# A change to a kernel

A Trainium2 kernel in raw Bass. Each change is traced through the code before it is run; then its result is given, and at the end why.

## The inputs

The reference program's inputs, by name, type and shape:

~~~text
x: float32 [32, 56, 128]
ctx_1024: float32 [32, 1500, 128]
L0_attn_Wq: float32 [128, 128]
L0_attn_Wk: float32 [128, 128]
L0_attn_Wv: float32 [128, 128]
L0_attn_Wa: float32 [128, 16]
L0_attn_Wg: float32 [128, 128]
L0_attn_Wo: float32 [128, 128]
L0_attn_A_log: float32 [16]
L0_attn_dt_bias: float32 [16]
L0_attn_rms_w: float32 [8]
L0_xattn_Wq: float32 [128, 128]
L0_xattn_bq: float32 [128]
L0_xattn_Wk: float32 [128, 128]
L0_xattn_bk: float32 [128]
L0_xattn_Wv: float32 [128, 128]
L0_xattn_bv: float32 [128]
L0_ffn_Wr: float32 [8, 128]
L0_ffn_Wg: float32 [8, 512, 128]
L0_ffn_Wu: float32 [8, 512, 128]
L0_ffn_Wd: float32 [8, 128, 512]
L1_attn_wq: float32 [128, 128]
L1_attn_wk: float32 [128, 128]
L1_attn_wv: float32 [128, 128]
L1_attn_wo: float32 [128, 128]
L1_xattn_Wq: float32 [128, 128]
L1_xattn_bq: float32 [128]
L1_xattn_Wk: float32 [128, 128]
L1_xattn_bk: float32 [128]
L1_xattn_Wv: float32 [128, 128]
L1_xattn_bv: float32 [128]
L1_xattn_Wo: float32 [128, 128]
L1_xattn_bo: float32 [128]
L1_ffn_router_w: float32 [128, 8]
L1_ffn_w1: float32 [8, 128, 512]
L1_ffn_b1: float32 [8, 512]
L1_ffn_w2: float32 [8, 512, 128]
L1_ffn_b2: float32 [8, 128]
L1_ffn_sw1: float32 [128, 512]
L1_ffn_sb1: float32 [512]
L1_ffn_sw2: float32 [512, 128]
L1_ffn_sb2: float32 [128]
~~~

## The kernel

This version passes the check below. Parts that the changes do not touch are left out, as marked.

~~~python
from contextlib import ExitStack
import numpy as np
import concourse.bass as bass
from concourse import mybir
F32 = mybir.dt.float32
F32R = mybir.dt.float32r
ALU = mybir.AluOpType
ACT = mybir.ActivationFunctionType
AX_X = mybir.AxisListType.X
B, L, D = 32, 56, 128
NT = B * L
S = 1500
H, DH = 16, 8
G, HG = 4, 4
# ... lines 15 to 17 left out
ST, SW = 12, S // 12
SB = 500
# ... lines 20 to 75 left out
    def inc(self, instruction):
        instruction.then_inc(self.sem, 1)
    def wait(self, engine, slot, k=None):
        k = self.per if k is None else k
        engine.wait_ge(self.sem, slot * self.per + (self.CREDIT * self.per + k))
def give(engine, *flows):
    for f in flows:
        engine.sem_inc(f.sem, f.CREDIT * f.per)
def rolled(engine, n, slot, lag=None, slot2=None):
# ... lines 85 to 106 left out
def normalize(g, tag):
    nc = g.nc
    with ExitStack() as ctx:
        sem = lambda n: g.semaphore(f"{tag}_{n}")
        sq = ctx.enter_context(nc.sbuf_tensor(f"{tag}_sq", [128, NT], F32))
        sd = ctx.enter_context(nc.sbuf_tensor(f"{tag}_sd", [128, NT], F32))
        mean_done, centred, squared, var_done, logged, rooted, normed = (
            sem(n) for n in ("mean", "centred", "squared", "var", "logged", "rooted", "normed"))
# ... lines 115 to 123 left out
        def _(act):
            for c in range(CH):
                act.wait_ge(centred, c + 1)
                nc.scalar.activation(chunk(sq, c), chunk(g.xn, c), ACT.Square).then_inc(squared, 1)
            for c in range(CH):
                act.wait_ge(var_done, c + 1)
                nc.scalar.activation(chunk(sd, c), g.bank(4 + c)[:, 0:CW], ACT.Ln, bias=g.eps_ln[:, 0:1]).then_inc(logged, 1)
# ... lines 131 to 133 left out
        def _(dve):
            for c in range(CH):
                dve.wait_ge(mean_done, c + 1)
                nc.vector.tensor_tensor(chunk(g.xn, c), chunk(g.xt, c), g.bank(c)[:, 0:CW], ALU.subtract).then_inc(centred, 1)
            for c in range(CH):
                dve.wait_ge(rooted, c + 1)
                nc.vector.tensor_tensor(chunk(g.xn, c), chunk(g.xn, c), chunk(sd, c), ALU.mult).then_inc(normed, 1)
            dve.wait_ge(normed, CH)
# ... lines 142 to 165 left out
def retention(g):
    nc, c_ = g.nc, g.c
    with ExitStack() as ctx:
        sem = lambda n: g.semaphore(f"ret_{n}")
# ... lines 170 to 180 left out
        with nc.Block() as block:
            @block.tensor
            def _(pe):
# ... lines 184 to 187 left out
                for c in range(CH):
# ... lines 189 to 191 left out
                    nc.tensor.matmul(g.bank(1)[:, 0:CW], g.w["Wk"][:], chunk(g.xn, c), start=True, stop=True).then_inc(projected, 1)
# ... lines 193 to 197 left out
            def _(act):
# ... lines 199 to 203 left out
                nc.scalar.activation(t1[:], t1[:], ACT.Ln, bias=1.0).then_inc(s_step, 1)
# ... lines 205 to 208 left out
                nc.scalar.activation(decay[:], t1[:], ACT.Ln, bias=g.eps_alpha[:, 0:1]).then_inc(s_step, 1)
                for c in range(CH):
# ... lines 211 to 214 left out
                    nc.scalar.copy(chunk(xk[:, 0, :], c), chunk(g.xn, c)).then_inc(copied, 1)
# ... lines 216 to 218 left out
            def _(dve):
                dve.wait_ge(a_done, 1)
                z_in = g.bank(7)[:, 0:PAIRS * H].rearrange("p (a h) -> p a h", h=H)
                nc.vector.tensor_tensor(t0[:], z_in, spread(g.w["dt_bias"][:], 1, PAIRS), ALU.add).then_inc(v_step, 1)
                dve.wait_ge(s_step, 4)
                nc.vector.scalar_tensor_tensor(out=t0[:], in0=t0[:], scalar=0.0, in1=t1[:], op0=ALU.max, op1=ALU.add).then_inc(v_step, 1)
# ... lines 225 to 227 left out
                for c in range(CH):
# ... lines 229 to 232 left out
                    nc.vector.reciprocal(r, r).then_inc(inv, 1)
# ... lines 234 to 240 left out
        vs = [sb(f"vs{u}", [128, D]) for u in range(2)]
# ... lines 242 to 245 left out
        parted, spreadq, dmade, v_out, v_copied, d_out, exped, masked, scored, weighed, pved, own, reduced = (
            flow(n) for n in ("parted", "spreadq", "dmade", "v_out", "v_copied", "d_out", "exped", "masked", "scored",
                              "weighed", "pved", "own", "reduced"))
        with nc.Block() as block:
# ... lines 250 to 260 left out
            def _(pe):
                give(pe, v_out, d_out, scored, pved)
                def slot(p, u, h):
                    parted.wait(pe, p)
                    v_copied.wait(pe, p - 1)
# ... lines 266 to 269 left out
                    exped.wait(pe, p - 1)
                    for k in range(2):
                        mm = nc.tensor.matmul(g.ps[:, 2 + k, 0:CW], c_["after"], dm[u][:, 8 * k:8 * k + 8, :], start=True, stop=True)
# ... lines 273 to 280 left out
                def lag(p, u, h):
                    weighed.wait(pe, p)
                    v_copied.wait(pe, p)
                    own.wait(pe, p - 1)
# ... lines 285 to 293 left out
            def _(act):
                give(act, v_copied, exped)
                def slot(p, u, h):
                    v_out.wait(act, p)
# ... lines 298 to 304 left out
            def _(dve):
# ... lines 306 to 312 left out
                def slot2(p, u, h):
                    exped.wait(dve, p)
# ... lines 315 to 320 left out
                def lag(p, u, h):
# ... lines 322 to 325 left out
                    own.wait(dve, p)
# ... lines 327 to 333 left out
        with nc.Block() as block:
            @block.tensor
            def _(pe):
                for c in range(CH):
                    nc.tensor.matmul(g.bank(c)[:, 0:CW], g.w["Wg"][:], chunk(g.xn, c), start=True, stop=True).then_inc(gate_out, 1)
                for c in range(CH):
                    pe.wait_ge(squared2, c + 1)
                    nc.tensor.matmul(g.bank(4 + c)[:, 0:CW], c_["head_mean"], chunk(sq1, c), start=True, stop=True).then_inc(meaned, 1)
# ... lines 342 to 345 left out
            def _(act):
# ... lines 347 to 351 left out
                for c in range(CH):
                    act.wait_ge(meaned, c + 1)
                    nc.scalar.activation(chunk(sq2, c), g.bank(4 + c)[:, 0:CW], ACT.Ln, bias=g.eps_rms[:, 0:1]).then_inc(logged2, 1)
# ... lines 355 to 357 left out
            def _(dve):
# ... lines 359 to 365 left out
                for c in range(CH):
                    dve.wait_ge(projected2, c + 1)
                    nc.vector.tensor_tensor(chunk(g.xt, c), chunk(g.xt, c), g.bank(c)[:, 0:CW], ALU.add).then_inc(added, 1)
                dve.wait_ge(added, CH)
def project_back(g, tag, weight, source, bias=None):
# ... lines 371 to 389 left out
def context_attention(g):
    nc, c_ = g.nc, g.c
    scale = 1.0 / float(np.float32(D) ** 0.5)
    with ExitStack() as ctx:
        sem = lambda n: g.semaphore(f"ctx_{n}")
# ... lines 395 to 398 left out
        q_out, q_done, k_out, k_done = sem("q_out"), sem("q_done"), sem("k_out"), sem("k_done")
        with nc.Block() as block:
            @block.tensor
            def _(pe):
                for c in range(CH):
                    nc.tensor.matmul(g.bank(c)[:, 0:CW], g.w["XWq"][:], chunk(g.xn, c), start=True, stop=True).then_inc(q_out, 1)
# ... lines 405 to 408 left out
            def _(dve):
                for c in range(CH):
                    dve.wait_ge(q_out, c + 1)
                    nc.vector.tensor_scalar(chunk(qq[:, 0, :], c), g.bank(c)[:, 0:CW], g.w["Xbq"][:, 0:1], None, ALU.add).then_inc(q_done, 1)
                dve.wait_ge(q_done, CH)
            @block.scalar
            def _(act):
                for c in range(CH):
                    act.wait_ge(k_out, c + 1)
                    nc.scalar.copy(chunk(qq[:, 1, :], c), g.bank(4 + c)[:, 0:CW]).then_inc(k_done, 1)
                act.wait_ge(k_done, CH)
        cx = [[sb(f"cx{u}{k}", [SW, ST, D]) for k in range(2)] for u in range(2)]
        ct = [sb(f"ct{k}", [128, 3, SB]) for k in range(2)]
# ... lines 422 to 426 left out
        parted, turned, c_copied, scored, peaked, exped, divided, p_turned, p_copied, pved, z_copied = (
            flow(n, k) for n, k in (("parted", 1), ("turned", 6), ("c_copied", 6), ("scored", 1), ("peaked", 3), ("exped", 1),
                                    ("divided", 2), ("p_turned", 3), ("p_copied", 3), ("pved", 1), ("z_copied", 1)))
        with nc.Block() as block:
# ... lines 431 to 440 left out
            def _(pe):
# ... lines 442 to 467 left out
                def slot2(p, u, h):
                    parted.wait(pe, p)
                    c_copied.wait(pe, p)
                    exped.wait(pe, p - 1)
# ... lines 472 to 480 left out
            def _(act):
# ... lines 482 to 487 left out
                def slot2(p, u, h):
                    peaked.wait(act, p)
                    p_turned.wait(act, p - 2)
                    exped.inc(nc.scalar.activation(pr[u][:].rearrange("p (n s) -> p n s", n=3), g.ps[:, 4:7, 0:SB], ACT.Exp,
                                                   bias=small[:, u, 2:3], scale=scale, accum_out=small[:, u, 3:4]))
                rolled(act, PAIRS, slot, None, slot2)
            @block.vector
            def _(dve):
# ... lines 496 to 499 left out
                def lag(p, u, h):
                    exped.wait(dve, p)
# ... lines 502 to 512 left out
                def slot2(p, u, h):
                    scored.wait(dve, p)
                    exped.wait(dve, p - 2)
                    c = g.bank(6)[:, SB + 4:SB + 5]
                    peaked.inc(nc.vector.tensor_reduce(small[:, u, 0:1], g.ps[:, 4:7, 0:SB], mybir.AxisListType.XY, ALU.max))
                    peaked.wait(dve, p, 1)
                    peaked.inc(nc.vector.tensor_tensor(small[:, u, 1:2], small[:, u, 0:1], c, ALU.add))
                    peaked.wait(dve, p, 2)
# ... lines 521 to 524 left out
def choose(g, tag, router, capacity=None):
    nc, c_ = g.nc, g.c
    with ExitStack() as ctx:
        sem = lambda n: g.semaphore(f"{tag}_{n}")
# ... lines 529 to 531 left out
        logits_out, centred, exped, stepped, counted, ready, weights_out, copied, kept = (
            sem(n) for n in ("logits_out", "centred", "exped", "stepped", "counted", "ready", "weights_out", "copied", "kept"))
# ... lines 534 to 536 left out
        with nc.Block() as block:
# ... lines 538 to 553 left out
            def _(act):
                act.wait_ge(centred, 1)
                nc.scalar.activation(sc[:], tmp[:], ACT.Exp).then_inc(exped, 1)
                act.wait_ge(weights_out, 1)
                for k in range(4):
                    n = min(4, TT - 4 * k) * 128
                    nc.scalar.copy(g.ct[:, k * 512:k * 512 + n], g.bank(5 + k if k < 3 else 0)[0:E, 0:n]).then_inc(copied, 1)
                act.wait_ge(copied, 4)
            @block.sync
            def _(sp):
                sp.wait_ge(copied, 4)
                sp.dma_start(g.ct_dram, g.ct[:]).then_inc(kept, 16)
                sp.wait_ge(kept, 16)
            @block.vector
            def _(dve):
# ... lines 569 to 577 left out
                dve.wait_ge(exped, 1)
# ... lines 579 to 620 left out
def experts_relu(g):
    nc, c_ = g.nc, g.c
    UN = CH * FT
    with ExitStack() as ctx:
        sem = lambda n: g.semaphore(f"ffn_{n}")
# ... lines 626 to 636 left out
        with nc.Block() as block:
            @block.sync
            def _(sp):
                def slot(e, u, h):
# ... lines 641 to 643 left out
                    sp.dma_start(wd[u][:].rearrange("p (f d) -> p f d", d=D), g.d["FWdT"][e].rearrange("(f p) d -> p f d", p=128)).then_inc(loaded[u], 16)
# ... lines 645 to 684 left out
            def _(dve):
                nc.vector.memset(zeros[:], 0.0).then_inc(zeroed, 1)
                give(dve, scaled, hidden)
                def slot(e, u, h):
                    dve.wait_ge(loaded[u], 64 * h + 64)
                    up_out.wait(dve, e - 2)
                    for c in range(CH):
                        scaled.inc(nc.vector.tensor_tensor(chunk(xg[u], c), chunk(g.xn, c), chunk(cb[u], c), ALU.mult))
# ... lines 693 to 698 left out
                for c in range(CH):
                    nc.vector.tensor_tensor(chunk(g.xt, c), chunk(g.xt, c), g.bank(c)[:, 0:CW], ALU.add).then_inc(added, 1)
# ... lines 701 to 704 left out
def causal_attention(g):
    nc, c_ = g.nc, g.c
    scale = DH ** -0.5
    with ExitStack() as ctx:
        sem = lambda n: g.semaphore(f"rot_{n}")
# ... lines 710 to 715 left out
        q_out, q_read, half, whole, copied = sem("q_out"), sem("q_read"), sem("half"), sem("whole"), sem("copied")
        sums_begun = sem("sums_begun")
        with nc.Block() as block:
            @block.tensor
            def _(pe):
                n = 0
                for c in range(CH):
                    for plain, swapped in (("RwqT", "RwqS"), ("RwkT", "RwkS")):
                        if n >= 2:
                            pe.wait_ge(whole, n - 1)
                        nc.tensor.matmul(g.bank(2 * (n % 2))[:, 0:CW], g.w[plain][:], chunk(g.xn, c), start=True, stop=True)
                        nc.tensor.matmul(g.bank(2 * (n % 2) + 1)[:, 0:CW], g.w[swapped][:], chunk(g.xn, c), start=True, stop=True).then_inc(q_out, 1)
                        n += 1
            @block.scalar
            def _(act):
                nc.scalar.copy(xq[:, 0, :], g.xn[:]).then_inc(copied, 1)
                act.wait_ge(copied, 1)
            @block.vector
            def _(dve):
                n = 0
                for c in range(CH):
                    for to in (qt, kt[:]):
                        dve.wait_ge(q_out, n + 1)
                        wide = lambda a: a.rearrange("p (b i) -> p b i", i=L)
                        by = lambda name: spread(c_[name], 1, CW // L)
# ... lines 741 to 743 left out
                        nc.vector.tensor_tensor(chunk(to, c), turned[:, 0, :], turned[:, 1, :], ALU.add).then_inc(whole, 1)
# ... lines 745 to 750 left out
        vs = [sb(f"vs{u}", [128, 2, D]) for u in range(2)]
# ... lines 752 to 754 left out
        parted, spreadk, v_out, v_copied, scored, hidden, peaked, centred, exped, summed, divided, p_turned, p_copied, pved, own, reduced = (
            flow(n, k) for n, k in (("parted", 1), ("spreadk", 1), ("v_out", 1), ("v_copied", 1), ("scored", 1), ("hidden", 1), ("peaked", 1),
                                    ("centred", 1), ("exped", 1), ("summed", 2), ("divided", 1), ("p_turned", 1), ("p_copied", 1),
                                    ("pved", 1), ("own", 1), ("reduced", 1)))
        padded = sem("padded")
        with nc.Block() as block:
            @block.gpsimd
            def _(pool):
                give(pool, spreadk)
                def slot(p, u, h):
                    scored.wait(pool, p - 2)
                    for k in range(2):
                        t = nc.gpsimd.tensor_tensor(kb[u][:, k], spread(kt[:, bass.ds(p * (2 * L) + k * L, L)], 1, H),
                                                    spread(c_["head_of"], 2, L), ALU.mult)
# ... lines 769 to 771 left out
            def _(pe):
                give(pe, v_out, scored, p_turned, pved)
                def slot(p, u, h):
                    parted.wait(pe, p)
                    v_copied.wait(pe, p - 1)
                    for k in range(2):
                        for v in range(2):
                            mm = nc.tensor.matmul(g.bank(0)[64 * v:64 * v + L, k * D:k * D + D], part[u][:, 0, k * L:k * L + L], g.w["RwvT"][:],
                                                  start=True, stop=True)
                    v_out.inc(mm)
# ... lines 782 to 788 left out
                def lag(p, u, h):
                    divided.wait(pe, p)
                    p_copied.wait(pe, p - 1)
                    for n in range(H // 2):
                        mm = nc.tensor.transpose(g.bank(2 + n // 4)[:, (n % 4) * 128:(n % 4) * 128 + 128],
                                                 pp[u][:, 2 * n:2 * n + 2, :].rearrange("p h j -> p (h j)"), c_["ident"])
                    p_turned.inc(mm)
                    p_copied.wait(pe, p)
                    v_copied.wait(pe, p)
                    own.wait(pe, p - 1)
                    pe.sem_inc(sums_begun, 1)
                    for k in range(2):
                        for n in range(H // 2):
                            for v in range(2):
                                j = n // 2
                                mm = nc.tensor.matmul(g.bank(6 + v)[32 * j:32 * j + 32, (2 * k + n % 2) * L:(2 * k + n % 2 + 1) * L],
                                                      vs[u][64 * v:64 * v + L, k, 32 * j:32 * j + 32],
# ... lines 806 to 809 left out
            def _(act):
                give(act, v_copied, exped, p_copied)
                def slot(p, u, h):
                    v_out.wait(act, p)
                    pved.wait(act, p - 2)
                    v_copied.inc(nc.scalar.copy(vs[u][:], g.bank(0)[:, 0:2 * D].rearrange("p (k d) -> p k d", k=2)))
                def slot2(p, u, h):
                    centred.wait(act, p)
                    exped.inc(nc.scalar.activation(ss[u][:], ss[u][:], ACT.Exp, scale=scale))
                def lag(p, u, h):
                    p_turned.wait(act, p)
                    pved.wait(act, p - 1)
                    p_copied.inc(nc.scalar.copy(pt[:].rearrange("p (a n) i -> p a (n i)", a=2), g.ps[:, 2:4, :]))
                rolled(act, PAIRS, slot, lag, slot2)
            @block.vector
            def _(dve):
# ... lines 826 to 828 left out
                give(dve, parted, hidden, peaked, centred, summed, divided, own, reduced)
                def slot(p, u, h):
                    scored.wait(dve, p - 2)
                    parted.inc(nc.vector.tensor_copy(part[u][:], xq[:, :, bass.ds(p * (2 * L), 2 * L)]))
                def slot2(p, u, h):
                    scored.wait(dve, p)
                    divided.wait(dve, p - 2)
                    hidden.inc(nc.vector.tensor_tensor(ss[u][:].rearrange("p (n h) i -> p n h i", n=2),
                                                       g.ps[:, 4:6, 0:CW].rearrange("p n (h i) -> p n h i", i=L),
                                                       spread(spread(c_["hide"], 1, 8), 1, 2), ALU.add))
                    hidden.wait(dve, p)
                    peaked.inc(nc.vector.tensor_reduce(st[:, u, 0, :], ss[u][:], AX_X, ALU.max))
                    peaked.wait(dve, p)
                    centred.inc(nc.vector.tensor_tensor(ss[u][:], ss[u][:], spread(st[:, u, 0, :], 2, L), ALU.subtract))
                def lag(p, u, h):
                    exped.wait(dve, p)
                    summed.inc(nc.vector.tensor_reduce(st[:, u, 1, :], ss[u][:], AX_X, ALU.add))
                    summed.wait(dve, p, 1)
                    summed.inc(nc.vector.reciprocal(st[:, u, 2, :], st[:, u, 1, :]))
# ... lines 848 to 852 left out
                    mask = c_["head_in_group"].rearrange("p (n v) -> p v n", v=2)
# ... lines 854 to 856 left out
                    own.inc(t)
                    own.wait(dve, p)
                    reduced.inc(nc.vector.tensor_reduce(ot[:, bass.ds(p * (2 * L), 2 * L)].rearrange("p (k i) -> p k i", k=2),
                                                        om[:].rearrange("p k v n i -> p k i (v n)"), AX_X, ALU.add))
                rolled(dve, PAIRS, slot, lag, slot2)
                reduced.wait(dve, PAIRS - 1)
        project_back(g, "roto", g.w["RwoT"][:], ot[:])
def head_attention(g):
    nc, c_ = g.nc, g.c
    scale = DH ** -0.5
    QW = HG * L
    V9 = DH + 1
    PEAKS = 2 * G * 3
    with ExitStack() as ctx:
        sem = lambda n: g.semaphore(f"hat_{n}")
        flow = lambda n, per=1: Flow(sem(n), per)
        sb = lambda n, s, t=F32: ctx.enter_context(nc.sbuf_tensor(f"hat_{n}", s, t))
        ct = [sb(f"ct{u}", [128, S]) for u in range(2)]
        kf, kl = sb("kf", [128, S]), sb("kl", [128, S], F32R)
        kh = [sb(f"kh{u}", [128, S], F32R) for u in range(2)]
        qn = sb("qn", [128, L], F32R)
        qm = [sb(f"qm{u}", [128, HG, L], F32R) for u in range(2)]
        k3 = [sb(f"k3{u}", [128, G, S], F32R) for u in range(2)]
        q3 = [sb(f"q3{u}", [128, G, QW], F32R) for u in range(2)]
        qf, qs = sb("qf", [96, G, L]), sb("qs", [96, G, L], F32R)
        vs = [sb(f"vs{u}", [SW, ST, H, V9]) for u in range(2)]
        pb = [sb(f"pb{k}", [SW, H * L]) for k in range(3)]
        tops, top = sb("tops", [128, 2 * G, 3]), sb("top", [128, 2 * G])
        om, on, rc = sb("om", [128, 3, L]), sb("on", [128, 2, L]), sb("rc", [128, 2, L])
        ot = sb("ot", [128, 2, NT])
        loaded, placed = ([sem(f"{n}{u}") for u in range(2)] for n in ("loaded", "placed"))
        (n_out, n_copied, n_spread, k_full, v_out, v_copied, q_out, q_split, q_spread, peak_out, peaked, topped, top_out, shifted, k_out, k_high, k_low,
         scored, exped, summed, own, picked, sum_out, inverted, normed) = (flow(n, k) for n, k in (
            ("n_out", 1), ("n_copied", 1), ("n_spread", 1), ("k_full", 3),
            ("v_out", 3), ("v_copied", 3), ("q_out", 1), ("q_split", 3), ("q_spread", 1), ("peak_out", PEAKS), ("peaked", PEAKS),
            ("topped", 1), ("top_out", 1), ("shifted", 1), ("k_out", 3), ("k_high", 3), ("k_low", 3),
# ... lines 893 to 898 stand in the diff
            def _(sp):
                def slot(p, u, h, keys, maxima, sums):
                    if keys:
                        v_out.wait(sp, p - 2)
                        k_out.wait(sp, p - 2)
                        sp.dma_start(ct[u][:], g.d["ctxT"][p]).then_inc(loaded[u], 16)
                    if maxima:
                        q = p - 1
                        k_high.wait(sp, q)
                        k_low.wait(sp, q)
                        scored.wait(sp, q - 2)
                        for n, part in enumerate((kh[1 - u], kl, kh[1 - u])):
                            for j in range(G):
                                sp.dma_start(k3[1 - u][32 * n:32 * n + 32, j, :].bitcast(F32), part[32 * j:32 * j + 32, :].bitcast(F32)).then_inc(placed[1 - u], 16)
                staged(sp, B, slot)
            @block.tensor
# ... lines 915 to 926 stand in the diff
                        picked.wait(pe, q - 1)
                        v_copied.wait(pe, q)
                    for n, w in ((0, 3), (3, 1)):
                        for j in range(G):
                            mm = nc.tensor.matmul(g.bank(PV)[32 * j:32 * j + V9 * w, n * L:(n + w) * L],
                                                  vs[u][:, t, HG * j + n:HG * j + n + w, :].rearrange("p h e -> p (h e)"),
                                                  pb[t % 3][:, (HG * j + n) * L:(HG * j + n + w) * L],
                                                  start=(t == 0 and n == 0), stop=(t == ST - 1), skip_group_check=True)
# ... lines 935 to 949 stand in the diff
                                q_spread.wait(pe, q)
                                shifted.wait(pe, q)
                                pe.wait_ge(placed[u], 12 * 16 * h)
                            exped.wait(pe, *((q, t - 1) if t >= 2 else (q - 1, ST - 1 + t)))
                            for j in range(G):
                                mm = nc.tensor.matmul(g.bank(2 * (t % 2) + j // 2)[0:SW, (j % 2) * QW:(j % 2 + 1) * QW],
                                                      k3[u][:, j, t * SW:(t + 1) * SW], q3[u][:, j, :], start=True, stop=True)
                            scored.inc(mm)
                        if maxima:
                            q = p - 1
# ... lines 960 to 1004 stand in the diff
                        mm = nc.tensor.matmul(g.bank(c)[:, 0:CW], g.w[f"HWo{n}"][:], chunk(ot[:, n, :], c), start=(n == 0), stop=(n == 1))
# ... lines 1006 to 1012 stand in the diff
                            q = p - 2
                            scored.wait(act, q, t + 1)
# ... lines 1015 to 1032 stand in the diff
                staged(act, B, slot)
            @block.gpsimd
            def _(pool):
                give(pool, q_spread, n_spread, k_high, k_low)
                pool.wait_ge(filled, 7)
                def slot(p, u, h, keys, maxima, sums):
                    if maxima:
                        q = p - 1
                        q_split.wait(pool, q, 1)
                        q_split.inc(nc.gpsimd.tensor_copy(qs[:], qf[:]))
                        q_split.wait(pool, q, 2)
                        q_split.inc(nc.gpsimd.tensor_tensor(qs[64:96], qf[64:96], qs[64:96].bitcast(F32), ALU.subtract))
                        q_split.wait(pool, q)
                        scored.wait(pool, q - 2)
                        for j in range(G):
                            t = nc.gpsimd.tensor_tensor(q3[1 - u][0:96, j, :].rearrange("p (h i) -> p h i", h=HG), spread(qs[:, j, :], 1, HG),
                                                        spread(c_["head_in_group"][0:96], 2, L), ALU.mult)
                        q_spread.inc(t)
                    if keys:
                        n_copied.wait(pool, p)
                        peak_out.wait(pool, p - 2)
                        n_spread.inc(nc.gpsimd.tensor_tensor(qm[u][:], spread(qn[:], 1, HG), spread(c_["head_in_group"], 2, L), ALU.mult))
                        if not isinstance(p, int) or p >= 2:
                            pool.wait_ge(placed[u], 12 * 16 * h)
                        if not isinstance(p, int) or p >= 1:
                            pool.wait_ge(placed[1 - u], 12 * 16 * (h + u))
                        for n in range(3):
                            cols = slice(n * SB, (n + 1) * SB)
                            k_full.wait(pool, p, n + 1)
                            k_high.inc(nc.gpsimd.tensor_copy(kh[u][:, cols], kf[:, cols]))
                            k_high.wait(pool, p, n + 1)
                            k_low.inc(nc.gpsimd.tensor_tensor(kl[:, cols], kf[:, cols], kh[u][:, cols].bitcast(F32), ALU.subtract))
                staged(pool, B, slot)
            @block.vector
            def _(dve):
                v = nc.vector
                v.memset(g.bank(PV), 0.0).then_inc(filled, 1)
                for u in range(2):
                    v.memset(k3[u][96:128].bitcast(F32), 1.0).then_inc(filled, 1)
                    v.memset(q3[u][96:128].bitcast(F32), 0.0).then_inc(filled, 1)
                    v.memset(vs[u][:, :, :, DH:V9], 1.0).then_inc(filled, 1)
# ... lines 1074 to 1095 stand in the diff
                        j, r, n = peak_of(m)
                        peaked.inc(v.tensor_reduce(tops[0:2 * L, 2 * j + r, n:n + 1], g.bank(PK + m % 2)[0:2 * L, 0:SB], AX_X, ALU.max))
                    if maxima:
                        q = p - 1
                        peaked.wait(dve, q)
                        top_out.wait(dve, q - 1)
                        topped.inc(v.tensor_reduce(top[0:2 * L, :], tops[0:2 * L], AX_X, ALU.max))
                    if maxima:
                        q = p - 1
                        top_out.wait(dve, q)
                        scored.wait(dve, q - 2)
                        shifted.inc(v.tensor_tensor(q3[1 - u][96:96 + 2 * G].rearrange("p g (c i) -> p (g c) i", c=2),
                                                    spread(g.bank(LAST)[96:96 + 2 * G, 0:2 * L], 1, 2 * G),
                                                    spread(c_["own_chunk"][96:96 + 2 * G], 2, 2 * L), ALU.mult))
                    if sums:
                        q = p - 2
                        summed.wait(dve, q)
                        picked.wait(dve, q - 1)
                        own.inc(v.tensor_tensor(om[:], g.bank(PV)[:, 0:3 * L].rearrange("p (h i) -> p h i", h=3),
                                                spread(c_["head_of_three"], 2, L), ALU.mult))
                        own.wait(dve, q)
                        normed.wait(dve, q - 1)
                        picked.inc(v.tensor_reduce(on[:, 0, :], om[:].rearrange("p h i -> p i h"), AX_X, ALU.add))
                        picked.inc(v.tensor_copy(on[:, 1, :], g.bank(PV)[:, 3 * L:4 * L]))
                staged(dve, B, slot)
                divide(B - 1)
                normed.wait(dve, B - 1)
                for c in range(CH):
                    for n in range(2):
                        t = v.tensor_scalar(chunk(ot[:, n, :], c), chunk(ot[:, n, :], c), g.w["Hbv2"][:, n:n + 1], None, ALU.add)
                    t.then_inc(biased, 1)
                for c in range(CH):
                    dve.wait_ge(projected, c + 1)
                    x = chunk(g.xt, c)
                    v.scalar_tensor_tensor(out=x, in0=g.bank(c)[:, 0:CW], scalar=g.w["Hbo"][:, 0:1], in1=x, op0=ALU.add, op1=ALU.add).then_inc(added, 1)
# ... lines 1131 to 1141 left out
def experts_silu(g):
    nc, c_ = g.nc, g.c
    UN = CH * FT
    N = E + 1
    with ExitStack() as ctx:
        sem = lambda n: g.semaphore(f"moe_{n}")
# ... lines 1148 to 1157 left out
        with nc.Block() as block:
            @block.sync
            def _(sp):
                sp.wait_ge(tenthed, 1)
                sp.dma_start(g.ct9_dram[E:N], tenth[:]).then_inc(kept, 16)
                sp.dma_start(g.ct9_dram[0:E], g.ct[:]).then_inc(kept, 16)
                sp.wait_ge(kept, 32)
                sp.dma_start(cts[:], g.ct9_dram).then_inc(weights_in, 16)
                def slot(e, u, h):
                    down_out.wait(sp, e - 2)
                    sp.dma_start(w1[u][:], g.d["Mw1"][e]).then_inc(loaded[u], 16)
                    sp.dma_start(w2[u][:].rearrange("p (f d) -> p f d", d=D), g.d["Mw2"][e].rearrange("(f p) d -> p f d", p=128)).then_inc(loaded[u], 16)
# ... lines 1170 to 1173 left out
            def _(pe):
                give(pe, up_out, down_out)
# ... lines 1176 to 1183 left out
                def slot(e, u, h):
                    for j in range(UN):
# ... lines 1186 to 1189 left out
                        up_out.inc(nc.tensor.matmul(g.bank(4 + j % 4)[:, 0:CW], w1[u][:, f * 128:f * 128 + 128], chunk(g.xn, c), start=True, stop=True))
                        if j >= 2:
                            down(e, u, j - 2)
                        elif not isinstance(e, int) or e > 0:
# ... lines 1194 to 1198 left out
            def _(act):
                give(act, rectified)
                def slot(e, u, h):
                    act.wait_ge(loaded[u], 64 * h + 64)
                    for j in range(UN):
                        up_out.wait(act, e, j + 1)
                        hidden.wait(act, *((e, j - 3) if j >= 4 else (e - 1, UN - 3 + j)))
                        rectified.inc(nc.scalar.activation(ss[:, j % 4, :], g.bank(4 + j % 4)[:, 0:CW], ACT.Silu, bias=b1[u][:, j % FT:j % FT + 1]))
                rolled(act, N, slot)
            @block.vector
            def _(dve):
                nc.vector.memset(tenth[:], 0.1).then_inc(tenthed, 1)
                give(dve, hidden)
# ... lines 1212 to 1219 left out
                for c in range(CH):
                    nc.vector.tensor_tensor(chunk(g.xt, c), chunk(g.xt, c), g.bank(c)[:, 0:CW], ALU.add).then_inc(added, 1)
# ... lines 1222 to 1225 left out
def padded_heads(a):
    out = np.zeros((2, G, 32, a.shape[1]), a.dtype)
    by_head = a.reshape(G, HG, DH, a.shape[1])
    for i in range(3):
        out[0, :, 9 * i:9 * i + DH] = by_head[:, i]
    out[1, :, 0:DH] = by_head[:, 3]
    return out.reshape(2, 128, a.shape[1])
SMALL = {
# ... lines 1234 to 1240 left out
    "HWq3": ("L1_xattn_Wq", lambda a: np.repeat(a.T.reshape(D, G, 1, 32), 3, axis=2).reshape(D, G * 96)),
    "Hbq3": ("L1_xattn_bq", lambda a: np.tile(a.reshape(G, 32).T, (4, 1))),
    "HWqT": ("L1_xattn_Wq", lambda a: a.T), "Hbq": ("L1_xattn_bq", lambda a: a[:, None]),
    "HWkT": ("L1_xattn_Wk", lambda a: a.T), "Hbk": ("L1_xattn_bk", lambda a: a[:, None]), "HWvT": ("L1_xattn_Wv", lambda a: a.T),
# ... lines 1245 to 1251 left out
def layouts(inputs):
    x = {"xT": inputs["x"].reshape(NT, D).T, "consts": constants()[0], "ctx": inputs["ctx_1024"],
# ... lines 1254 to 1262 left out
def decoder(nc, d, out, upto=99):
    g = Shared()
    g.nc, g.d, g.small = nc, d, list(SMALL) + ["Mb2"]
    with ExitStack() as ctx:
        g.semaphores = []
        sb = lambda n, s, t=F32: ctx.enter_context(nc.sbuf_tensor(n, s, t))
        g.xt, g.xn = sb("xt", [128, NT]), sb("xn", [128, NT])
        _, at = constants()
        g.consts = sb("constants", [128, sum(w for _, w in at.values())])
# ... lines 1272 to 1274 left out
        g.ps = ctx.enter_context(nc.psum_tensor("banks", [128, 8, 512], F32))
        g.bank = lambda k: g.ps[:, k, :]
        g.ct = sb("ct", [E, NT])
# ... lines 1278 to 1283 left out
        for f, *a in (stages[:upto] if isinstance(upto, int) else stages[upto[0]:upto[1]]):
# ... lines 1285 to 1306 left out
~~~

## The check

Each version is built for the chip and then run in the instruction-level simulator with its race detector on. The run must end, and the outputs must be finite and agree with the reference within bounds. A version can fail by a data race, a semaphore race, a deadlock, NaN or inf, wrong values, a read of memory that it has not written, or a refusal by the build. The simulator fills memory that was never written with NaN and refuses most reads of bytes that still belong to an earlier tile.

## Change 1, to the kernel above

~~~diff
--- before.py
+++ after.py
@@ -893,6 +893,10 @@
             ("scored", ST), ("exped", ST), ("summed", ST), ("own", 1), ("picked", 2), ("sum_out", 1), ("inverted", 1), ("normed", 1)))
         projected, filled, added, biased = sem("projected"), sem("filled"), sem("added"), sem("biased")
         MISC, PV, PK, LAST = 7, 6, 4, 5
+        NEXT, SUMS = G * L, G * L + L
+        V_AT, Q_AT, K_AT = 1, 5, 7
+        AT = [2, 3, 3, 3, 2, 1, 2, 3, 3, 2, 0, 0]
+        BEFORE = [sum(AT[:t]) for t in range(ST)]
         peak_of = lambda m: (m % G, (m // G) % 2, m // (2 * G))
         with nc.Block() as block:
             @block.sync
@@ -915,12 +919,11 @@
             def _(pe):
                 give(pe, n_out, v_out, q_out, peak_out, top_out, k_out, scored, summed, sum_out)
                 pe.wait_ge(filled, 7)
-                def sum_weights(q, split):
+                def sum_weights(q):
                     picked.wait(pe, q)
-                    q_split.wait(pe, split, 1)
                     normed.wait(pe, q - 1)
-                    nc.tensor.matmul(g.bank(MISC)[:, 0:L], c_["spread_sum"], on[:, 0, :], start=True, stop=True)
-                    sum_out.inc(nc.tensor.matmul(g.bank(MISC)[:, L:2 * L], c_["spread_sum4"], on[:, 1, :], start=True, stop=True))
+                    nc.tensor.matmul(g.bank(MISC)[:, SUMS:SUMS + L], c_["spread_sum"], on[:, 0, :], start=True, stop=True)
+                    sum_out.inc(nc.tensor.matmul(g.bank(MISC)[:, SUMS + L:SUMS + 2 * L], c_["spread_sum4"], on[:, 1, :], start=True, stop=True))
                 def weigh(q, u, t):
                     exped.wait(pe, q, t + 1)
                     if t == 0:
@@ -935,15 +938,6 @@
                     summed.inc(mm)
                 def slot(p, u, h, keys, maxima, sums):
                     for t in range(ST):
-                        if maxima and t < 3:
-                            if t == 0:
-                                k_full.wait(pe, p - 1)
-                            else:
-                                v_copied.wait(pe, p - 1, t)
-                            for n in range(4):
-                                mm = nc.tensor.matmul(g.bank(MISC)[0:SW, n * D:(n + 1) * D], ct[1 - u][:, (4 * t + n) * SW:(4 * t + n + 1) * SW],
-                                                      g.w["HWvT"][:], start=True, stop=True)
-                            v_out.inc(mm)
                         if sums:
                             q = p - 2
                             if t == 0:
@@ -960,45 +954,55 @@
                             if t == 0:
                                 n_spread.wait(pe, q)
                                 k_high.wait(pe, q)
-                            for m in (2 * t, 2 * t + 1):
+                            for m in range(BEFORE[t], BEFORE[t] + AT[t]):
                                 peaked.wait(pe, *((q, m - 1) if m >= 2 else (q - 1, PEAKS - 1 + m)))
                                 if m == 1:
                                     shifted.wait(pe, q - 1)
                                 j, r, n = peak_of(m)
                                 peak_out.inc(nc.tensor.matmul(g.bank(PK + m % 2)[0:2 * L, 0:SB], qm[1 - u][32 * j:32 * j + 32, 2 * r:2 * r + 2, :],
                                                               kh[1 - u][32 * j:32 * j + 32, n * SB:(n + 1) * SB], start=True, stop=True))
-                        if maxima and t == 3:
-                            v_copied.wait(pe, p - 1, 3)
-                            for j in range(G):
-                                mm = nc.tensor.matmul(g.bank(MISC)[0:96, j * L:(j + 1) * L], g.w["HWq3"][:, 96 * j:96 * j + 96],
-                                                      g.xn[:, bass.ds((p - 1) * L, L)], start=True, stop=True)
-                            q_out.inc(mm)
-                        if t == 4 and sums and (not isinstance(p, int) or p >= 3):
-                            sum_weights(p - 3, p - 1 if maxima else p - 2)
-                        if keys and t == 5:
-                            q_split.wait(pe, p - 1, 1)
-                            normed.wait(pe, p - 3)
-                            k_full.wait(pe, p - 1)
-                            n_out.inc(nc.tensor.matmul(g.bank(MISC)[:, 0:L], g.w["HWqT"][:], g.xn[:, bass.ds(p * L, L)], start=True, stop=True))
-                        if keys and 6 <= t < 9:
-                            n = t - 6
+                        if maxima and 0 <= t - V_AT < 3:
+                            n = t - V_AT
+                            if n == 0:
+                                k_full.wait(pe, p - 1)
+                            else:
+                                v_copied.wait(pe, p - 1, n)
+                            for i in range(4 * n, 4 * n + 4):
+                                mm = nc.tensor.matmul(g.bank(MISC)[0:SW, (i % 4) * D:(i % 4 + 1) * D], ct[1 - u][:, i * SW:(i + 1) * SW],
+                                                      g.w["HWvT"][:], start=True, stop=True)
+                            v_out.inc(mm)
+                        if t == Q_AT:
+                            if maxima:
+                                v_copied.wait(pe, p - 1, 3)
+                                for j in range(G):
+                                    mm = nc.tensor.matmul(g.bank(MISC)[0:96, j * L:(j + 1) * L], g.w["HWq3"][:, 96 * j:96 * j + 96],
+                                                          g.xn[:, bass.ds((p - 1) * L, L)], start=True, stop=True)
+                                q_out.inc(mm)
+                            if keys:
+                                n_out.inc(nc.tensor.matmul(g.bank(MISC)[:, NEXT:NEXT + L], g.w["HWqT"][:], g.xn[:, bass.ds(p * L, L)],
+                                                           start=True, stop=True))
+                            if sums and (not isinstance(p, int) or p >= 3):
+                                sum_weights(p - 3)
+                        if keys and 0 <= t - K_AT < 3:
+                            n = t - K_AT
                             if n == 0:
                                 pe.wait_ge(loaded[u], 16 * h + 16)
+                                q_split.wait(pe, p - 1, 1)
                                 n_copied.wait(pe, p)
+                                normed.wait(pe, p - 3)
                             else:
                                 k_full.wait(pe, p, n)
                             k_out.inc(nc.tensor.matmul(g.bank(MISC)[:, 0:SB], g.w["HWkT"][:], ct[u][:, n * SB:(n + 1) * SB], start=True, stop=True))
+                        if maxima and t == 10:
+                            topped.wait(pe, p - 1)
+                            top_out.inc(nc.tensor.matmul(g.bank(LAST)[96:96 + 2 * G, 0:2 * L], top[0:2 * L, :], c_["minus_ident"][0:2 * L, 0:2 * L],
+                                                         start=True, stop=True))
                         if sums and t >= 1:
                             weigh(p - 2, u, t - 1)
                     if sums:
                         weigh(p - 2, u, ST - 1)
-                    if maxima:
-                        q = p - 1
-                        topped.wait(pe, q)
-                        top_out.inc(nc.tensor.matmul(g.bank(LAST)[96:96 + 2 * G, 0:2 * L], top[0:2 * L, :], c_["minus_ident"][0:2 * L, 0:2 * L],
-                                                     start=True, stop=True))
                 staged(pe, B, slot)
-                sum_weights(B - 1, B - 1)
+                sum_weights(B - 1)
                 pe.wait_ge(biased, CH)
                 for c in range(CH):
                     for n in range(2):
@@ -1006,7 +1010,7 @@
                     mm.then_inc(projected, 1)
             @block.scalar
             def _(act):
-                give(act, n_copied, v_copied, k_full, exped)
+                give(act, v_copied, k_full, exped)
                 def slot(p, u, h, keys, maxima, sums):
                     for t in range(ST):
                         if sums:
@@ -1015,18 +1019,15 @@
                             summed.wait(act, *((q, t - 2) if t >= 3 else (q - 1, ST - 2 + t)))
                             exped.inc(nc.scalar.activation(pb[t % 3][:].rearrange("p (n i) -> p n i", n=2), g.ps[0:SW, 2 * (t % 2):2 * (t % 2) + 2, 0:2 * QW],
                                                            ACT.Exp, scale=scale))
-                        if maxima and t < 3:
-                            v_out.wait(act, p - 1, t + 1)
-                            if t == 0:
+                        if maxima and 0 <= t - V_AT < 3:
+                            n = t - V_AT
+                            v_out.wait(act, p - 1, n + 1)
+                            if n == 0:
                                 summed.wait(act, p - 3)
-                            v_copied.inc(nc.scalar.copy(vs[1 - u][:, 4 * t:4 * t + 4, :, 0:DH],
+                            v_copied.inc(nc.scalar.copy(vs[1 - u][:, 4 * n:4 * n + 4, :, 0:DH],
                                                         g.bank(MISC)[0:SW, :].rearrange("p (t h e) -> p t h e", t=4, e=DH)))
-                        if keys and t == 5:
-                            n_out.wait(act, p)
-                            n_spread.wait(act, p - 1)
-                            n_copied.inc(nc.scalar.activation(qn[:], g.bank(MISC)[:, 0:L], ACT.Identity, bias=g.w["Hbq"][:, 0:1]))
-                        if keys and 6 <= t < 9:
-                            n = t - 6
+                        if keys and 0 <= t - K_AT < 3:
+                            n = t - K_AT
                             k_out.wait(act, p, n + 1)
                             k_low.wait(act, p - 1, n + 1)
                             k_full.inc(nc.scalar.activation(kf[:, n * SB:(n + 1) * SB], g.bank(MISC)[:, 0:SB], ACT.Identity, bias=g.w["Hbk"][:, 0:1]))
@@ -1074,22 +1075,30 @@
                 dve.wait_ge(filled, 7)
                 def divide(q):
                     sum_out.wait(dve, q)
-                    inverted.inc(v.reciprocal(rc[:], g.bank(MISC)[:, 0:2 * L].rearrange("p (n i) -> p n i", n=2)))
+                    inverted.inc(v.reciprocal(rc[:], g.bank(MISC)[:, SUMS:SUMS + 2 * L].rearrange("p (n i) -> p n i", n=2)))
                     inverted.wait(dve, q)
                     normed.inc(v.tensor_tensor(ot[:, :, bass.ds(q * L, L)], on[:], rc[:], ALU.mult))
-                give(dve, q_split, peaked, topped, shifted, own, picked, inverted, normed)
+                give(dve, n_copied, q_split, peaked, topped, shifted, own, picked, inverted, normed)
                 def slot(p, u, h, keys, maxima, sums):
-                    if sums and not maxima:
-                        divide(p - 3)
-                    for m in range(PEAKS if maxima else 0):
-                        if m == 10 and (not isinstance(p, int) or p >= 3):
-                            divide(p - 3)
-                        q = p - 1
-                        if m == 8:
+                    def from_queries():
+                        if maxima:
+                            q = p - 1
                             q_out.wait(dve, q)
                             q_spread.wait(dve, q - 1)
                             q_split.inc(v.tensor_tensor(qf[:], g.bank(MISC)[0:96, 0:G * L].rearrange("p (g i) -> p g i", g=G),
                                                         spread(g.w["Hbq3"][0:96, :], 2, L), ALU.add))
+                        if keys:
+                            n_out.wait(dve, p)
+                            n_spread.wait(dve, p - 1)
+                            n_copied.inc(v.tensor_scalar(qn[:], g.bank(MISC)[:, NEXT:NEXT + L], g.w["Hbq"][:, 0:1], None, ALU.add))
+                        if sums and (not isinstance(p, int) or p >= 3):
+                            divide(p - 3)
+                    if not maxima:
+                        from_queries()
+                    for m in range(PEAKS if maxima else 0):
+                        if m == BEFORE[Q_AT + 1]:
+                            from_queries()
+                        q = p - 1
                         peak_out.wait(dve, q, m + 1)
                         if m == 0:
                             topped.wait(dve, q - 1)
~~~

### Trace

1. The diff, hunk by hunk.
- Hunk 1: adds `NEXT` = 224, `SUMS` = 280, `V_AT, Q_AT, K_AT` = 1, 5, 7, `AT` and `BEFORE`.
- Hunk 2 (PE): `sum_weights` loses `q_split.wait` and writes bank 7 columns 280:336 and 336:392.
- Hunk 3 (PE): removes the V block at t < 3, with its `k_full` and `v_copied` waits.
- Hunk 4 (PE): peak matmuls follow `AT`; V moves to t = 1..3; `q_out`, `n_out` (columns 224:280) and `sum_weights` all go to t = 5; K moves to t = 7..9; `top_out` (bank 5) moves to t = 10. The waits `q_split`, `normed`, `k_full` before `n_out` go; `q_split` and `normed` reappear before K.
- Hunk 5: ScalarE no longer gives `n_copied`.
- Hunk 6 (ScalarE): V and K copies follow the new t; the `qn` activation is removed with its two waits.
- Hunk 7 (VectorE): `divide` reads 280:392; `from_queries` holds `q_split`, the new `qn` write and `divide`, at m = `BEFORE[6]`; VectorE gives `n_copied`.

2. Counts. `AT` sums to 2+3+3+3+2+1+2+3+3+2 = 24 = `PEAKS`. `BEFORE` = 0, 2, 5, 8, 11, 13, 14, 16, 19, 22, 24, 24, so m runs 0..23 once, in order, and `BEFORE[6]` = 14. Columns in bank 7: queries 0:224, next 224:280, sums 280:392, all under 512 and disjoint.

3. The new `qn` write, `v.tensor_scalar(qn[:], g.bank(MISC)[:, NEXT:NEXT + L], g.w["Hbq"][:, 0:1], None, ALU.add)`. It has one PSUM tensor input and an SBUF pointer scalar, the form that `context_attention` uses with `Xbq`. The output is `F32R`; VectorE already writes `q3`, an `F32R` tensor, in `shifted.inc`. `n_spread.wait(dve, p - 1)` keeps it behind GpSimd's read of `qn`, and GpSimd reads after `n_copied.wait(pool, p)`. The credit for `n_copied` is given once, now by VectorE.

4. Bank 7 in a full slot, PE in program order. At t = 1 V part 0 waits for `k_full(p - 1)`, ScalarE's last K read. At t = 2 and 3 it waits for `v_copied(p - 1, n)`. At t = 5 `v_copied.wait(pe, p - 1, 3)` precedes three groups of writes: `q_out.inc(mm)` on 0:224, `n_out.inc` on 224:280, then `sum_weights(p - 3)` on 280:392. At t = 7 K part 0 writes 0:500 after `q_split(p - 1, 1)`, `n_copied(p)` and `normed(p - 3)`, which cover all three VectorE reads. Byte for byte, each overwrite stands behind its reader.

5. The suspicion: do the three groups at t = 5 overlap VectorE's reads of the same bank? The Trainium skill, "PSUM — Partial Sum Buffer", states that two engines on one bank and quadrant at the same time collide even at different columns, and that PSUM is to be guarded by bank and quadrant rather than by address. The `q_split` read covers partitions 0:96; `n_out` and the sums write all 128. The quadrants are shared. The direct waits do not help: the `q_split` read waits on `q_out` and `q_spread` only, the `qn` read on `n_out` and `n_spread` only, neither on `sum_out`.

6. An indirect order may still close it in a slot with `maxima`. `from_queries()` is called at m = 14, after VectorE has passed `peak_out.wait(dve, q, m + 1)` for m = 13. Peak 13 is `range(13, 14)`, issued at t = 5 ahead of the `Q_AT` block. So VectorE knows peak 13, then `q_out`, and nothing later. Peak 14 is issued at t = 6, after the sums, but its wait comes after `from_queries()` returns. The indirect order stops short of the `n_out` and sum matmuls.

7. Trips by hand. The body of `staged` is left out, so the flags are taken from the indices used: keys on p, maxima on p − 1, sums on p − 2.
- p = 0, keys only: `n_out` writes 224:280, VectorE reads after `n_out.wait`, K waits for `n_copied(0)`. One writer, one reader, ordered.
- p = 1, keys and maxima: PE issues the four `HWq3` matmuls, the last increments `q_out`, and the `HWqT` matmul follows with no wait. VectorE passes `q_out.wait(dve, 0)`; `q_spread.wait(dve, -1)` is met by the credit. It reads bank 7, 0:224. No semaphore orders this read against the `n_out` write to 224:280 in either direction.
- p = 16: the same pair, and more. `sum_weights(13)` waits for `picked(13)` and `normed(12)`, both incremented by VectorE in slot 15, before this slot's reads. The two sum matmuls are therefore unordered with both the `q_split` read and the `qn` read.
- p = 32, maxima and sums: the `q_split` read against the sum matmuls remains.
- p = 33, sums only: `sum_weights(30)` then `divide(30)` after `sum_out.wait`; ordered. The closing `sum_weights(31)` waits for `normed(30)`.

Three of the removed lines were guards of this kind: `q_split.wait(pe, split, 1)` before the sums and `q_split.wait(pe, p - 1, 1)` with `normed.wait(pe, p - 3)` before `n_out`. Moving to disjoint columns removes the byte overlap and leaves the bank shared between TensorE and VectorE with nothing ordering them, from slot 1 on.

8. Deadlock in the new order. PE at t = 7 issues peaks 16..18 before K. Peak 16 needs `peaked(q, 15)`, that is VectorE's reduce for m = 14, which follows `from_queries()`. That needs `q_out`, `n_out`, `sum_out`, all issued at t = 5, and `q_spread(q - 1)`, `n_spread(p - 1)` from GpSimd's previous slot. GpSimd's `n_spread(p)` needs `n_copied(p)` and `peak_out(p - 2)`, both earlier. ScalarE's V copy at t = 1 waits for `summed(p - 3)`, finished at the end of PE's previous slot; its K copy waits for `k_low(p - 1)`. No cycle forms.

9. `top_out` at t = 10. `topped.wait(pe, p - 1)` follows all 24 reduces, the last peak being issued at t = 9, so VectorE has finished with bank 5. VectorE's `topped` needs `peaked(q)` and `top_out(q - 1)`, neither later than t = 9. The next write to bank 5 is m = 1 of the next slot, behind `shifted.wait(pe, q - 1)`. This move is ordered on both sides.

10. Written-bits and values. Every new matmul in bank 7 has `start=True, stop=True`, so a cleared bit costs nothing and the data of neighbouring columns stay. The reads of 224:280 and 280:392 each follow their own write through `n_out` and `sum_out`. `ct[1 - u]` is still protected by `v_out.wait(sp, p - 2)`, and `on` is rewritten only after `normed.wait(dve, q - 1)`.

11. Weighing. Counts, credits, operands and wait cycles hold. The fault is in bank 7 at t = 5: VectorE's `q_split` read and the `n_out` matmul, first at p = 1, and the sum matmuls against both VectorE reads from p = 3. No semaphore orders them on any schedule, and the matmul is issued directly after the one that releases the reader. Whether the detector flags by order or only by overlap in time is the open point; the Trainium skill does not say. The forecast is a PSUM bank conflict, reported as a data race.

Verdict before the run: it fails with a data race (chance of passing: 24 in 100).

### Result

The version failed with a data race.

~~~text
PsumBankConflict: PSUM bank conflict (core 0): DVE READ(banks) and the earlier PE WRITE(banks) both use PSUM bank 7, partitions 0-31, and nothing orders them: the earlier instruction is PE instruction #2695 and engine DVE is only synchronized with PE instructions through #2694.
Prior Instruction I-4160 :  PE Matmult out=[dt.float32@banks_set+3808:[[4096, 128], [1, 56]]] in=[dt.float32@xn_set+56:[[1792, 128], [1, 56]], dt.float32@w_HWqT_set:[[128, 128], [1, 128]]] start_tensor_calc=True stop_tensor_calc=True tile_size=(128, 128) tile_position=(0, 0)  update:S[hat_n_out]++1
Current Instruction I-6623 : DVE TensorTensor wait:S[hat_q_spread]>=2 out=[dt.float32@hat_qf_set:[[224, 96], [1, 224]]] in=[dt.float32@banks_set+3584:[[4096, 96], [1, 224]], dt.float32@w_Hbq3_set:[[4, 96], [1, 4], [0, 56]]] op=AluOpType.add  update:S[hat_q_split]++1
~~~

## Trying a fix

Step 7's p = 1 trip found it: VectorE I-6623 waits only for `q_out`, hence PE #2694, while I-4160, the `HWqT` matmul, is #2695. A repair must make `q_out` cover every bank 7 write at `Q_AT`, the sums included, so the `HWq3` group must come last.

~~~diff
--- before.py
+++ after.py
@@ -975,8 +975,4 @@
                             if maxima:
                                 v_copied.wait(pe, p - 1, 3)
-                                for j in range(G):
-                                    mm = nc.tensor.matmul(g.bank(MISC)[0:96, j * L:(j + 1) * L], g.w["HWq3"][:, 96 * j:96 * j + 96],
-                                                          g.xn[:, bass.ds((p - 1) * L, L)], start=True, stop=True)
-                                q_out.inc(mm)
                             if keys:
                                 n_out.inc(nc.tensor.matmul(g.bank(MISC)[:, NEXT:NEXT + L], g.w["HWqT"][:], g.xn[:, bass.ds(p * L, L)],
@@ -984,4 +980,9 @@
                             if sums and (not isinstance(p, int) or p >= 3):
                                 sum_weights(p - 3)
+                            if maxima:
+                                for j in range(G):
+                                    mm = nc.tensor.matmul(g.bank(MISC)[0:96, j * L:(j + 1) * L], g.w["HWq3"][:, 96 * j:96 * j + 96],
+                                                          g.xn[:, bass.ds((p - 1) * L, L)], start=True, stop=True)
+                                q_out.inc(mm)
                         if keys and 0 <= t - K_AT < 3:
                             n = t - K_AT
~~~

With `maxima`, VectorE's first bank 7 read now waits for the last matmul of the `Q_AT` block, and TensorE completes in order. Without it, only one group is written. K still waits for all three reads. `sum_weights` now precedes `q_out`, but its `picked` and `normed` waits concern earlier VectorE slots, so no cycle appears. Counts and columns are unchanged. The remaining risk is a hidden fault in the moved V, K or `top_out` work, or in the left-out `staged`. Chance of passing: 87 in 100.

The patched version passed the check.

The run confirms that issuing the `HWq3` group last orders the bank 7 accesses at `Q_AT`; the patched version was not run on a chip. The patch cures the fault. `HWq3` now waits behind `sum_weights`. "waits only for `q_out`" leaves out `q_spread`, which I-6623 shows; that wait orders the read against no bank 7 write at `Q_AT`. "must come last" is too strong: VectorE could wait for `n_out` and `sum_out` before its first read in `from_queries`. "Without it, only one group is written" rests on flags inferred for the left-out `staged`.

## Why change 1 failed

The deciding rule is from the Trainium skill, "PSUM — Partial Sum Buffer": guard PSUM by bank and quadrant, even at disjoint columns. Before the change, `q_split.wait(pe, p - 1, 1)` held the `HWqT` matmul, and `q_split.wait(pe, split, 1)` the sums, until the read had finished.

On a chip, an overlap in time raises `PSUM_COLLISION`, status 1004, and the colliding read mostly returns wrong data (this kernel was not run on a chip).

The trace in hindsight. Steps 5, 6 and 7 decide the case and hold: the bank rule, the indirect order that stops at peak 13, and the pair at p = 1. The message settles the open point of step 11: the detector flags by missing order ("nothing orders them"). The sum matmuls against both VectorE reads, from p = 3, were not reported. The patched version closes that pair as well, because `sum_weights(p - 3)` now precedes the matmuls that increment `q_out`. Step 7 inferred the flags of the left-out `staged` and the credit; `xn_set+56` agrees with p = 1.

To carry over. When several matmul outputs are packed into disjoint columns of one PSUM bank and the waits between them are dropped, check that every read of that bank by another engine is ordered against each matmul of the group that writes a quadrant it reads, not only against its own producer. Either the read waits for the matmul, or the matmul waits for the read.
